# A change to a kernel

A Trainium2 kernel in raw Bass. Each change is traced through the code before it is run; then its result is given, and at the end why.

## The inputs

From the reference program:

~~~python
kernel_name = 'mk_hybrid_d1_jaxref_r8_3c020f'
~~~

The reference program's inputs, by name, type and shape:

~~~text
L0_attn_a_hidden_states: float32 [4, 512, 128]
L0_attn_a_rms1_w: float32 [128]
L0_attn_a_rms2_w: float32 [128]
L0_attn_a_in_proj_w: float32 [128, 512]
L0_attn_a_conv_w: float32 [256, 1, 4]
L0_attn_a_conv_b: float32 [256]
L0_attn_a_x_proj_w: float32 [256, 96]
L0_attn_a_dt_proj_w: float32 [64, 256]
L0_attn_a_dt_proj_b: float32 [256]
L0_attn_a_A_log: float32 [256, 16]
L0_attn_a_D_skip: float32 [256]
L0_attn_a_out_proj_w: float32 [256, 128]
L0_attn_a_router_w: float32 [128, 8]
L0_attn_a_Wg: float32 [8, 128, 512]
L0_attn_a_Wu: float32 [8, 128, 512]
L0_attn_a_Wd: float32 [8, 512, 128]
L0_attn_b_W_dq: float32 [64, 128]
L0_attn_b_W_uq: float32 [128, 64]
L0_attn_b_W_dkv: float32 [64, 128]
L0_attn_b_W_uk: float32 [128, 64]
L0_attn_b_W_uv: float32 [128, 64]
L0_attn_b_W_o: float32 [128, 128]
L0_ffn_w_gate: int32 [384, 128]
L0_ffn_w_up: int32 [384, 128]
L0_ffn_w_down: int32 [128, 384]
~~~

## The kernel

This version passes the check below. Parts that the changes do not touch are left out, as marked.

~~~python
from contextlib import ExitStack
import concourse.bass as bass
from concourse import mybir
F32 = mybir.dt.float32
BF16 = mybir.dt.bfloat16
I32 = mybir.dt.int32
U32 = mybir.dt.uint32
ALU = mybir.AluOpType
ACT = mybir.ActivationFunctionType
AX = mybir.AxisListType.X
P = 128
EPS = 1e-5
NEG = -1.0e38
class Chain:
    def __init__(self, eng, sem):
        self.eng, self.sem, self.n = eng, sem, 0
    def link(self, ins):
        self.n += 1
        ins.then_inc(self.sem, 1)
        self.eng.wait_ge(self.sem, self.n)
def build(nc, x_in, rms1_w, rms2_w, in_proj_w, conv_w, conv_b, x_proj_w, dt_proj_w, dt_proj_b,
          A_log, D_skip, out_proj_w, router_w, Wg, Wu, Wd, W_dq, W_uq, W_dkv, W_uk, W_uv, W_o,
          w_gate, w_up, w_down, out):
    NB, L, D = x_in.shape
    NT = NB * L // P
    TB = L // P
    DI = in_proj_w.shape[1] // 2
    CT = DI // P
    NS = A_log.shape[1]
# ... lines 30 to 36 left out
    NH, HS = 16, D // 16
    HG = 4
    HB = 2
    HL = HB * L
    QS = float(HS) ** -0.5
# ... lines 42 to 46 left out
    with ctx:
        def sb(name, shape, dt=F32):
            return ctx.enter_context(nc.sbuf_tensor(name, shape, dt))
        def sem(name):
            return ctx.enter_context(nc.semaphore(name))
        ps = ctx.enter_context(nc.psum_tensor("ps", [P, 8, 512], F32))
        def bank(k, n=1):
            return ps[:, k, :] if n == 1 else ps[:, k:k + n, :]
# ... lines 55 to 57 left out
        xT = sb("xT", [P, 2, L])
        stats = sb("stats", [P, NT, 6])
        mv = sb("mv", [P, NT, 2])
        small = sb("small", [P, 4, NT])
        ident = sb("ident", [P, P])
        cmask = sb("cmask", [P, L])
        identb = sb("identb", [P, P], BF16)
        kmask = sb("kmask", [P, P], BF16)
        neghalf = sb("neghalf", [P, NT])
        moew = sb("moew", [P, 2, 3, FF])
# ... lines 68 to 78 stand in the diff
        wtok = sb("wtok", [P, NT, NE])
        iota8 = sb("iota8", [P, NE])
        wqq = sb("wqq", [P, D])
        junk_r = sb("junk_r", [P, 2 * TB])
# ... lines 83 to 89 stand in the diff
            n = 1
            for s in shape:
                n *= s
            words = n if dt != BF16 else n // 2
            a = arena[:, at[0]:at[0] + words]
            at[0] += words
            assert at[0] <= ARENA, at[0]
            if dt != F32:
                a = a.bitcast(dt)
            names = " ".join(f"a{i}" for i in range(len(shape)))
            if len(shape) == 1:
                return a
            return a.rearrange(f"p ({names}) -> p {names}", **{f"a{i}": s for i, s in enumerate(shape)})
# ... lines 103 to 114 left out
        sel = carve([2 * NS, P], BF16)
# ... lines 116 to 124 left out
        bc3 = carve([HL], BF16)
# ... lines 126 to 131 left out
        at[0] = scan_from
        bs = carve([2, HL])
# ... lines 134 to 140 stand in the diff
        wflt = carve([3, HID])
        adq, auq, adkv, auk, auv, ao = (carve([P]) for _ in range(6))
# ... lines 143 to 145 left out
        hh = carve([2, FT, L])
        at[0] = 0
# ... lines 148 to 160 stand in the diff
        s_x = [sem(f"x_loaded{b}") for b in range(NB)]
        s_w = sem("mamba_weights_loaded")
# ... lines 163 to 171 left out
        s_wpc = sem("weight_prep_copied")
# ... lines 173 to 183 left out
        s_dts = sem("dt_ready")
        s_bc3 = sem("bc_split_ready")
# ... lines 186 to 191 stand in the diff
        s_dl = sem("delta_ready")
        s_dx = sem("dx_ready")
        s_bps = sem("b_broadcast_done")
        s_cps = sem("c_broadcast_done")
        s_bs = sem("b_copied")
# ... lines 197 to 199 left out
        s_hc = sem("hC_ready")
        s_ys = sem("y_summed")
# ... lines 202 to 226 left out
        s_fd = sem("ffn_down_done")
        s_fa = sem("ffn_added")
# ... lines 229 to 244 stand in the diff
        s_ot = sem("o_copied")
        s_ott = sem("o_transposed")
        s_ya = sem("attn_added")
        block = ctx.enter_context(nc.Block())
        def wait(eng, s, n):
            if not isinstance(n, int) or n > 0:
# ... lines 251 to 256 stand in the diff
                 (w2c[:, :], rms2_w.rearrange("(p o) -> p o", o=1)),
                 (ipw[:, :], in_proj_w), (dtw[0:RK, :], dt_proj_w), (rw[:, :], router_w),
# ... lines 259 to 261 left out
        for e in range(CT):
            rows = x_proj_w[e * P:e * P + P, :]
# ... lines 264 to 267 left out
        def turn(rows, cols=P):
# ... lines 269 to 272 left out
        for src, dst in ((0, wgT), (1, wuT), (2, None)):
# ... lines 274 to 278 left out
        prep += [(turn(QL), auq[:, 0:QL], ident[:], True, auqT[0:QL, :], 0),
                 (turn(P), ao[:, :], ident[:], True, aoT[:, :], 0),
                 (turn(P), adq[0:QL, :], auqT[0:QL, :], False, wqq[:], n0 + 1),
                 (turn(P), auqT[0:QL, :], adq[0:QL, :], False, aqqT[:, :], n0 + 1),
                 (turn(KVL), auk[:, 0:KVL], aqqT[:, :], False, akT[0:KVL, :], n0 + 4),
                 (turn(KVL), auv[:, 0:KVL], aoT[:, :], False, av[0:KVL, :], n0 + 2),
# ... lines 285 to 295 stand in the diff
            sp.sem_inc(s_acc, 2)
            for b in range(NB):
                sp.dma_start(x[:, tiles(b), :], xd[b]).then_inc(s_x[b], 16)
            for dst, src in (
# ... lines 300 to 304 left out
            ):
                sp.dma_start(dst, src).then_inc(s_aw, 16)
            with sp.Fori(0, NE // 2) as pair:
                e0 = pair * 2
                for k in range(2):
                    sp.wait_ge(s_dn, e0 * 4 + 4 * (k + 1))
                    e = e0 + k
                    for i, w in enumerate((Wg, Wu)):
                        sp.dma_start(moew[:, k, i, :],
# ... lines 314 to 319 stand in the diff
            sp.wait_ge(s_out, 16 * NB)
        @block.gpsimd
        def _(pool):
            G = nc.gpsimd
            ch = Chain(pool, s_pch)
            G.memset(ident[:], 0.0)
# ... lines 326 to 333 stand in the diff
            G.affine_select(out=cmask[:, L - P:L], in_=cmask[:, L - P:L], compare_op=ALU.is_ge, fill=NEG,
                            base=0, pattern=[[-1, P]], channel_multiplier=1)
            G.affine_select(out=kmask[:], in_=kmask[:], compare_op=ALU.is_ge, fill=NEG,
                            base=0, pattern=[[1, P]], channel_multiplier=-1)
            G.iota(iota8[:], pattern=[[1, NE]], base=0, channel_multiplier=0,
                   allow_small_or_imprecise_dtypes=True)
# ... lines 340 to 357 stand in the diff
                G.tensor_tensor(small[:, 2, col:col + width], small[:, src, col:col + width],
                                neghalf[:, col:col + width], ALU.pow).then_inc(s_rstd, 1)
            for h in range(HB):
                for c in range(HB):
                    b = HB * h + c
                    powers(5 * h + 2 * c + 1, TB * b, TB)
                    powers(5 * h + 2 * c + 2, TB * b, TB)
                for c in range(HB):
                    pool.wait_ge(s_dl, HB * h + c + 1)
                    G.tensor_tensor(dx[:, :, c * L:c * L + L], delta[:, :, c * L:c * L + L],
                                    xc[:, :, c * L:c * L + L], ALU.mult).then_inc(s_dx, 1)
                pool.wait_ge(s_dx, HB * h + HB)
                with pool.Fori(0, NS // 2) as pair:
                    n0 = pair * 2
                    for k in range(2):
                        n = n0 + (h * NS + k)
                        pool.wait_ge(s_bs, n + 1)
                        for e in range(CT):
                            pool.wait_ge(s_scan, 2 * n + e + 1)
# ... lines 377 to 385 stand in the diff
            ch = Chain(act, s_ach)
            for dst, src in loads:
                act.dma_start(dst, src).then_inc(s_w, 16)
            S.preload_act_table(ACT.Exp)
            act.wait_ge(s_w, 16 * len(loads))
            S.activation(aneg[:, :, :], aneg[:, :, :], ACT.Exp).then_inc(s_aexp, 1)
            act.wait_ge(s_aw, 16 * 9)
            S.copy(wflt[:, :, :], wint[:, :, :]).then_inc(s_wflt, 1)
            for h in range(HB):
                for c in range(HB):
                    b = HB * h + c
                    act.wait_ge(s_tr, b + 1)
                    S.activation(xT[:, c, :], bank(c), ACT.Copy, scale=w1c[:, 0:1]).then_inc(s_xT, 1)
                for c in range(HB):
                    b = HB * h + c
                    banks = ((2, 3, 4, 5), (6, 7, 0, 1))[c]
                    for e in range(CT):
                        act.wait_ge(s_ip, 4 * b + e + 1)
                        S.copy(xip[:, c, e, 4:4 + L], bank(banks[e])).then_inc(s_xi, 1)
                    for e in range(CT):
                        act.wait_ge(s_ip, 4 * b + 2 + e + 1)
                        S.activation(zs[:, e, c * L:c * L + L], bank(banks[2 + e]), ACT.Silu).then_inc(s_zs, 1)
                for c in range(HB):
                    b = HB * h + c
                    for e in range(CT):
                        act.wait_ge(s_cv, 2 * b + e + 1)
                        S.activation(xc[:, e, c * L:c * L + L], bank((2, 6)[c] + e), ACT.Silu,
                                     bias=convb[:, e:e + 1]).then_inc(s_xc, 1)
# ... lines 414 to 437 left out
                for c in range(HB):
                    b = HB * h + c
                    act.wait_ge(s_tr2, b + 1)
                    S.activation(h2T[:, b, :], bank(6 + c), ACT.Copy, scale=w2c[:, 0:1]).then_inc(s_h2T, 1)
                act.wait_ge(s_rx, h + 1)
                S.activation(small_r(h), small_r(h), ACT.Exp).then_inc(s_re, 1)
            act.wait_ge(s_wt, HB)
            S.preload_act_table(ACT.Silu)
            with act.Fori(0, NE // 2) as pair:
                e0 = pair * 2
                for j in range(2 * NB):
                    for f in range(FT):
# ... lines 450 to 452 left out
                        S.activation(sg[:, f % 2, :], bank(f % 2), ACT.Silu).then_inc(s_sg, 1)
            def ffn(p):
                for b in range(NB):
                    q = p * NB + b
                    act.wait_ge(s_ft, q + 1)
                    S.copy(xT[:, b % 2, :], bank(6 + b % 2)).then_inc(s_fxT, 1)
                    for f in range(HT):
                        m = q * HT + f
                        act.wait_ge(s_fg, m + 1)
                        wait(act, s_fh, m - 1)
                        S.activation(fsg[:, m % 2, :], bank(m % 2), ACT.Silu, scale=DQ).then_inc(s_fs, 1)
            ffn(0)
# ... lines 465 to 504 stand in the diff
            V = nc.vector
            ch = Chain(dve, s_dch)
            count = {"var": 0}
            def moments(src, b, n=TB):
# ... lines 509 to 515 left out
            def power(n):
                count["var"] += 1
                n.then_inc(s_var, 1)
                dve.wait_ge(s_rstd, count["var"])
# ... lines 520 to 527 left out
            V.tensor_copy(identb[:], ident[:])
            V.tensor_copy(sel[:, :, :], selr[:, :].unsqueeze(2).to_broadcast([P, 2 * NS, P]))
            for e in range(CT):
                for k in range(DC):
                    V.tensor_scalar(convd[:, e, k, :], ident[:], convw[:, e, k:k + 1], None, ALU.mult)
                last = V.tensor_scalar(dskd[:, e, :], ident[:], dsk[:, e:e + 1], None, ALU.mult)
# ... lines 534 to 549 stand in the diff
                    sl = slice(TB * b, TB * b + TB)
                    dve.wait_ge(s_x[b], 16)
                    moments(x, b)
                    power(V.tensor_scalar(small[:, 1, sl], mv[:, sl, 1], EPS, None, ALU.add))
# ... lines 554 to 566 left out
                for c in range(HB):
                    b = HB * h + c
                    cs = slice(c * L, c * L + L)
                    src = ps[0:96, (5, 1)[c], :]
# ... lines 571 to 577 left out
                for c in range(HB):
# ... lines 579 to 583 left out
                    V.scalar_tensor_tensor(u[:, c, :, :], v[:, c, :, :], -1.0, v[:, c, :, :],
                                           ALU.mult, ALU.min).then_inc(s_v, 1)
                for c in range(HB):
                    b = HB * h + c
                    dve.wait_ge(s_u, b + 1)
                    V.scalar_tensor_tensor(delta[:, :, c * L:c * L + L], v[:, c, :, :], 0.0, u[:, c, :, :],
                                           ALU.max, ALU.add).then_inc(s_dl, 1)
# ... lines 591 to 594 left out
                with dve.Fori(0, NS // 2) as pair:
                    n0 = pair * 2
                    for k in range(2):
                        n = n0 + (h * NS + k)
                        for e in range(CT):
                            dve.wait_ge(s_da, 2 * n + e + 1)
                            dve.wait_ge(s_dbx, 2 * n + e + 5)
                            dve.wait_ge(s_hc, 2 * n + e + 1)
                            V.tensor_tensor_scan(hst[:, e, :], dA[:, k, e, :], dBx[:, k, e, :], 0.0,
                                                 ALU.mult, ALU.add).then_inc(s_scan, 1)
                        dve.wait_ge(s_cps, n + 1)
# ... lines 606 to 616 stand in the diff
                    b = HB * h + c
                    dve.wait_ge(s_op, b + 1)
                    V.tensor_tensor(r[:, tiles(b), :], bank(4 + c).rearrange("p (j d) -> p j d", j=TB),
                                    r[:, tiles(b), :], ALU.add).then_inc(s_r, 1)
                dve.wait_ge(s_r, HB * h + HB)
                sl = slice(2 * TB * h, 2 * TB * h + 2 * TB)
# ... lines 623 to 637 left out
                V.tensor_tensor(sc, lg, m8.unsqueeze(2).to_broadcast([P, NTH, NE]), ALU.subtract).then_inc(s_rx, 1)
# ... lines 639 to 655 left out
            with dve.Fori(0, NE // 2) as pair:
# ... lines 657 to 664 left out
                def add(j):
# ... lines 666 to 680 left out
            def layernorm(b, k, done):
                sl = slice(TB * b, TB * b + TB)
# ... lines 683 to 688 left out
            def ffn(p):
                def head(b):
                    if p == 0:
                        ch.link(V.tensor_tensor(x[:, tiles(b), :], x[:, tiles(b), :], r[:, tiles(b), :], ALU.add))
                    else:
                        dve.wait_ge(s_ya, TB * (b + 1))
                    wait(dve, s_ft, p * NB + b - 1)
                    layernorm(b, b % 2, s_fn)
                def hid(b, f):
# ... lines 698 to 700 left out
                    if f == 0:
                        wait(dve, s_fd, p * NB + b - 1)
                    V.tensor_tensor(fhh[:, b % 2, f, :], fsg[:, m % 2, :], bank(2 + m % 2), ALU.mult).then_inc(s_fh, 1)
                def add(b):
                    q = p * NB + b
                    dve.wait_ge(s_fd, q + 1)
                    V.scalar_tensor_tensor(x[:, tiles(b), :], bank(4 + b % 2).rearrange("p (j d) -> p j d", j=TB),
                                           DQ * DQ, x[:, tiles(b), :], ALU.mult, ALU.add).then_inc(s_fa, 1)
                head(0)
                for b in range(NB):
                    if b + 1 < NB:
                        head(b + 1)
                    for f in range(HT):
                        hid(b, f)
                        if f == 1 and b:
                            add(b - 1)
# ... lines 717 to 766 stand in the diff
            T = nc.tensor
            def mm(o, l, rr, start=True, stop=True):
                return T.matmul(o, l, rr, start=start, stop=stop)
            pe.wait_ge(s_const, 2)
            pe.wait_ge(s_wflt, 1)
            pe.wait_ge(s_aw, 16 * 9)
# ... lines 773 to 779 stand in the diff
                    pe.wait_ge(s_rx, h)
                for c in range(HB):
                    b = HB * h + c
                    pe.wait_ge(s_nb, b + 1)
                    for j in range(TB):
                        last = T.transpose(ps[:, c, j * P:j * P + P], nb[:, c, j, :], ident[:])
                    last.then_inc(s_tr, 1)
                pe.wait_ge(s_xT, HB * h + HB)
                for c in range(HB):
                    banks = ((2, 3, 4, 5), (6, 7, 0, 1))[c]
                    for m in range(4):
                        mm(bank(banks[m]), ipw[:, m * P:m * P + P], xT[:, c, :]).then_inc(s_ip, 1)
# ... lines 792 to 812 left out
                for c in range(HB):
                    b = HB * h + c
                    pe.wait_ge(s_dts, b + 1)
                    for e in range(CT):
                        mm(bank((2, 6)[c] + e), dtw[0:RK, e * P:e * P + P], dts[0:RK, c, :]).then_inc(s_dtp, 1)
                pe.wait_ge(s_v, HB * h + HB)
                pe.wait_ge(s_bc3, HB * h + HB)
# ... lines 820 to 853 stand in the diff
                        for e in range(CT):
                            last = mm(ps[:, 4 + c, j * P:j * P + P], zs[:, e, c * L + j * P:c * L + j * P + P],
# ... lines 856 to 897 left out
            def ffn(p):
# ... lines 899 to 905 left out
                def gate_up(b, f):
                    m = (p * NB + b) * HT + f
                    wait(pe, s_fh, m - 1)
                    mm(bank(m % 2), wgT[:, f * P:f * P + P], xT[:, b % 2, :]).then_inc(s_fg, 1)
                    mm(bank(2 + m % 2), wuT[:, f * P:f * P + P], xT[:, b % 2, :]).then_inc(s_fu, 1)
                def down(b):
                    q = p * NB + b
                    pe.wait_ge(s_fh, q * HT + HT)
                    wait(pe, s_fa, q - 1)
# ... lines 915 to 927 left out
                            down(b - 1)
# ... lines 929 to 1017 stand in the diff
_INS = ["L0_attn_a_" + n for n in _INS] + ["L0_attn_b_" + n for n in
# ... lines 1019 to 1021 left out
def kernel(**inputs):
# ... lines 1023 to 1027 left out
    arrays, args = {}, []
    for name in _INS:
        a = _np.ascontiguousarray(inputs[name])
        arrays[f"in_{name}"] = a
        args.append(nc.dram_tensor(f"in_{name}", a.shape, _mybir.dt.from_np(a.dtype), kind="ExternalInput").ap())
# ... lines 1033 to 1036 left out
~~~

## The check

Each version is built for the chip and then run in the instruction-level simulator with its race detector on. The run must end, and the outputs must be finite and agree with the reference within bounds. A version can fail by a data race, a semaphore race, a deadlock, NaN or inf, wrong values, a read of memory that it has not written, or a refusal by the build. The simulator fills memory that was never written with NaN and refuses most reads of bytes that still belong to an earlier tile.

## Change 1, to the kernel above

~~~diff
--- before.py
+++ after.py
@@ -68,11 +68,8 @@
         wgT = sb("wgT", [P, HID])
         wuT = sb("wuT", [P, HID])
         wdT = sb("wdT", [P, HT, D])
-        wqm = sb("wqm", [P, HG, D])
         mT = sb("mT", [P, D])
         vx = sb("vx", [P, D])
-        hmask = sb("hmask", [P, HG])
-        hone = sb("hone", [P, HG])
         w1c = sb("w1c", [P, 1])
         w2c = sb("w2c", [P, 1])
         rw = sb("rw", [P, NE])
@@ -83,7 +80,7 @@
         rmax = sb("rmax", [P, 2 * TB, 8])
         ridx = sb("ridx", [P, 2 * TB, 8], U32)
         req = sb("req", [P, 2, 2 * TB, NE])
-        ARENA = 35 * 1024
+        ARENA = 38 * 1024
         arena = sb("arena", [P, ARENA])
         at = [0]
         def carve(shape, dt=F32):
@@ -134,7 +131,7 @@
         dA = carve([2, CT, HL])
         dBx = carve([2, CT, HL])
         hst = carve([CT, HL])
-        hC = carve([CT, HL])
+        hC = carve([2, CT, HL])
         assert v_to <= at[0]
         at[0] = scan_from
         wint = carve([3, HID], I32)
@@ -148,13 +145,20 @@
         fsg = carve([2, L])
         fhh = carve([2, HT, L])
         at[0] = 0
-        qm = carve([HG, L])
-        qa = carve([2, HG, L])
-        km = carve([2, HG, L])
-        vv = carve([2, TB, NH, 32])
-        pt = carve([2, HG, L])
-        ot = carve([HG, L])
-        zm = carve([TB, HG, P])
+        QR = 7 * HS
+        MR = QR + 3
+        qq = carve([NB, NH // 2, L], BF16)
+        kk = carve([NB, NH // 2, L], BF16)
+        vv = carve([NB, TB, NH, 32])
+        pt = carve([2, 4, L])
+        ot = carve([4, L])
+        qp = carve([2, 3, L], BF16)
+        qr = carve([2, L])
+        nm = carve([2, TB, 2, NH // 2])
+        nr = carve([2, TB, 2, NH // 2])
+        m3 = carve([2, TB, 2, 3, NH // 2], BF16)
+        mrow = carve([2, L], BF16)
+        onesr = carve([NH // 2, L], BF16)
         junk = carve([2, L])
         rs = carve([TB, NH])
         yn = carve([TB, D])
@@ -186,6 +190,8 @@
         s_dtp = sem("dt_proj_done")
         s_v = sem("softplus_input_ready")
         s_aexp = sem("exp_A_ready")
+        s_ones = sem("ones_placed")
+        s_vv1 = sem("values_cleared")
         s_vv0 = sem("attn_buffers_cleared")
         s_rs = sem("reciprocal_sum_ready")
         s_u = sem("softplus_log_ready")
@@ -229,16 +235,19 @@
         s_an = sem("attn_normalised")
         s_at = sem("attn_transposed")
         s_axT = sem("attn_xT_ready")
-        s_aq = sem("attn_q_done")
-        s_ak = sem("attn_k_done")
+        s_aq = sem("attn_qk_done")
         s_av = sem("attn_v_done")
-        s_qm = sem("q_masked")
-        s_km = sem("k_masked")
+        s_qh = sem("first_part_ready")
+        s_qr = sem("rest_ready")
+        s_qp = sem("parts_ready")
+        s_qk = [[sem(f"{w}_rows_placed{b}") for w in "qk"] for b in range(NB)]
         s_vv = sem("v_ready")
         s_s1 = sem("scores_q_major")
         s_mx = sem("row_max_ready")
-        s_zq = sem("q_with_max_done")
-        s_qa = sem("q_with_max_ready")
+        s_m3 = sem("max_parts_ready")
+        s_mt = sem("max_transposed")
+        s_mr = sem("max_rows_ready")
+        s_mp = [sem(f"max_rows_placed{b}") for b in range(NB)]
         s_s2 = sem("scores_k_major")
         s_ex = sem("exp_done")
         s_pv = sem("pv_done")
@@ -251,6 +260,7 @@
                 eng.wait_ge(s, n)
         def tiles(b):
             return slice(TB * b, TB * b + TB)
+        max_rows = bank(7).bitcast(BF16)[0:3 * NH, 0:L]
         def small_r(h):
             return wtok[:, 2 * TB * h:2 * TB * h + 2 * TB, :]
         loads = [(w1c[:, :], rms1_w.rearrange("(p o) -> p o", o=1)),
@@ -285,11 +295,30 @@
                  (turn(P), adkv[0:KVL, :], akT[0:KVL, :], False, mT[:], n0 + 5),
                  (turn(P), adkv[0:KVL, :], av[0:KVL, :], False, vx[:], n0 + 6)]
         NPREP = len(prep)
+        PAIRS, UNITS, LAG = NH // 2, (NH // 4) * TB, 2
+        steps = [("project", 0), ("project", 1)]
+        for a in range(NB * PAIRS + PAIRS + LAG):
+            b, j = divmod(a, PAIRS)
+            if b < NB:
+                steps.append(("maxima", b, j))
+                if j == PAIRS - 1:
+                    steps.append(("place_max", b))
+                if j == 3 and b + 2 < NB:
+                    steps.append(("project", b + 2))
+            for c in (2 * (a - PAIRS - LAG), 2 * (a - PAIRS - LAG) + 1):
+                if 0 <= c < NB * UNITS:
+                    steps.append(("unit", c))
+                    if c % UNITS == UNITS - 1:
+                        steps.append(("finish", c // UNITS))
+        def attend(**parts):
+            for name, *args in steps:
+                if name in parts:
+                    parts[name](*args)
         @block.sync
         def _(sp):
             sp.sem_inc(s_dbx, 4)
             sp.sem_inc(s_scan, 4)
-            sp.sem_inc(s_ys, 2)
+            sp.sem_inc(s_ys, 4)
             sp.sem_inc(s_hc, 2)
             sp.sem_inc(s_hm, 2)
             sp.sem_inc(s_dn, 8)
@@ -314,6 +343,23 @@
                                      w[bass.ds(e, 1), :, :].rearrange("e p f -> (e p) f")).then_inc(s_mw[k], 16)
                     sp.dma_start(moew[:, k, 2, :].rearrange("p (t d) -> p t d", t=FT),
                                  Wd[bass.ds(e, 1), :, :].rearrange("e (t p) d -> p (e t) d", p=P)).then_inc(s_mw[k], 16)
+            sp.wait_ge(s_vv0, 2)
+            for b in range(NB):
+                for r in range(2):
+                    sp.dma_start(kk[64 * r + QR:64 * r + MR, b, :, :], onesr[0:3, :, :]).then_inc(s_ones, 16)
+            def project(b):
+                for w, (dst, parts) in enumerate(((qq, (0, 0, 1, 0, 2, 1, 1)), (kk, (0, 1, 0, 2, 0, 1, 2)))):
+                    sp.wait_ge(s_qp, 2 * (2 * b + w) + 2)
+                    for n, part in enumerate(parts):
+                        for r in range(2):
+                            sp.dma_start(dst[64 * r + HS * n:64 * r + HS * n + HS, b, :, :],
+                                         qp[64 * r:64 * r + 64, w, part, :]).then_inc(s_qk[b][w], 16)
+            def place_max(b):
+                sp.wait_ge(s_mr, b + 1)
+                for r in range(2):
+                    sp.dma_start(qq[64 * r + QR:64 * r + MR, b, :, :],
+                                 mrow[3 * PAIRS * r:3 * PAIRS * (r + 1), b % 2, :]).then_inc(s_mp[b], 16)
+            attend(project=project, place_max=place_max)
             for b in range(NB):
                 sp.wait_ge(s_fa, NB + b + 1)
                 sp.dma_start(od[b], x[:, tiles(b), :]).then_inc(s_out, 16)
@@ -326,8 +372,6 @@
             G.memset(selr[:, :], 0.0)
             G.memset(cmask[:], 0.0)
             G.memset(kmask[:], 0.0)
-            G.memset(hmask[:], 0.0)
-            G.memset(hone[:], 0.0)
             ch.link(G.memset(neghalf[:], -0.5))
             G.affine_select(out=ident[:], in_=ident[:], compare_op=ALU.not_equal, fill=1.0, base=0,
                             pattern=[[-1, P]], channel_multiplier=1).then_inc(s_const, 1)
@@ -340,18 +384,6 @@
             for q in range(3):
                 ch.link(G.affine_select(out=selr[:, :], in_=selr[:, :], compare_op=ALU.not_equal, fill=1.0,
                                         base=-2 * NS * q, pattern=[[-1, 2 * NS]], channel_multiplier=1))
-            for g in range(4):
-                sl = slice(32 * g, 32 * g + 32)
-                ch.link(G.memset(hmask[sl, :], 1.0))
-                ch.link(G.affine_select(out=hmask[sl, :], in_=hmask[sl, :], compare_op=ALU.is_ge, fill=0.0,
-                                        base=0, pattern=[[-HS, HG]], channel_multiplier=1))
-                ch.link(G.affine_select(out=hmask[sl, :], in_=hmask[sl, :], compare_op=ALU.is_ge, fill=0.0,
-                                        base=HS - 1, pattern=[[HS, HG]], channel_multiplier=-1))
-                ch.link(G.affine_select(out=hone[sl, 0:HG - 1], in_=hone[sl, 0:HG - 1], compare_op=ALU.not_equal,
-                                        fill=1.0, base=-HS, pattern=[[-HS, HG - 1]], channel_multiplier=1))
-                ch.link(G.affine_select(out=hone[sl, HG - 1:HG], in_=hone[sl, HG - 1:HG],
-                                        compare_op=ALU.not_equal, fill=1.0, base=0,
-                                        pattern=[[-HS, 1]], channel_multiplier=1))
             pool.sem_inc(s_const, 1)
             def powers(n, col, width, src=1):
                 pool.wait_ge(s_var, n)
@@ -377,9 +409,32 @@
                             G.tensor_tensor(dBx[:, k, e, :], dx[:, e, :], bs[:, k, :],
                                             ALU.mult).then_inc(s_dbx, 1)
                 powers(5 * h + 5, 2 * TB * h, 2 * TB)
-            for p in range(3):
+            def ffn_powers(p):
                 for b in range(NB):
                     powers(5 * HB + NB * p + b + 1, TB * b, TB)
+            ffn_powers(0)
+            def project(b):
+                powers(5 * HB + NB + b + 1, TB * b, TB)
+                for w in range(2):
+                    n = 2 * b + w
+                    pool.wait_ge(s_qr, n + 1)
+                    if b:
+                        pool.wait_ge(s_qk[b - 1][w], 16 * 14)
+                    G.tensor_copy(qp[:, w, 1, :], qr[:, w, :]).then_inc(s_qp, 1)
+                    pool.wait_ge(s_qp, 2 * n + 1)
+                    G.tensor_tensor(qp[:, w, 2, :], qr[:, w, :], qp[:, w, 1, :], ALU.subtract).then_inc(s_qp, 1)
+            def place_max(b):
+                k = b % 2
+                pool.wait_ge(s_mx, (b + 1) * NH * TB)
+                wait(pool, s_mt, b - 1)
+                src, rest = nm[:, k, :, :, :], nr[:, k, :, :, :]
+                first, second, third = (m3[:, k, :, :, c, :] for c in range(3))
+                ch.link(G.tensor_copy(first, src))
+                ch.link(G.tensor_tensor(rest, src, first, ALU.subtract))
+                ch.link(G.tensor_copy(second, rest))
+                G.tensor_tensor(third, rest, second, ALU.subtract).then_inc(s_m3, 1)
+            attend(project=project, place_max=place_max)
+            ffn_powers(2)
         @block.scalar
         def _(act):
             S = nc.scalar
@@ -465,40 +520,33 @@
             def project(b):
                 act.wait_ge(s_at, b + 1)
                 S.copy(xT[:, b % 2, :], bank(7)).then_inc(s_axT, 1)
-                act.wait_ge(s_aq, b + 1)
-                for i in range(HG):
-                    S.activation(qm[:, i, :], bank(7), ACT.Copy, scale=hmask[:, i:i + 1]).then_inc(s_qm, 1)
-                act.wait_ge(s_ak, b + 1)
-                for i in range(HG):
-                    S.activation(km[:, b % 2, i, :], bank(7), ACT.Identity, scale=hmask[:, i:i + 1],
-                                 bias=hone[:, i:i + 1]).then_inc(s_km, 1)
+                for w in range(2):
+                    act.wait_ge(s_aq, 2 * b + w + 1)
+                    if b:
+                        act.wait_ge(s_qk[b - 1][w], 16 * 14)
+                    S.copy(qp[:, w, 0, :], bank(7)).then_inc(s_qh, 1)
                 act.wait_ge(s_av, b + 1)
-                S.copy(vv[:, b % 2, :, :, 0:HS], bank(7).rearrange("p (t h d) -> p t h d", t=TB, d=HS)).then_inc(s_vv, 1)
-            def with_max(b):
-                for i in range(HG):
-                    act.wait_ge(s_zq, HG * b + i + 1)
-                    S.copy(qa[:, b % 2, i, :], bank(7)).then_inc(s_qa, 1)
-            def exps(b, i):
-                for kt in range(TB):
-                    m = (b * HG + i) * TB + kt
-                    if m >= 2:
-                        act.wait_ge(s_pv, m - 1)
-                    for g in range(4):
-                        act.wait_ge(s_s2, 4 * m + g + 1)
-                        S.activation(pt[:, kt % 2, g, kt * P:L], ps[:, g, kt * P:L], ACT.Exp).then_inc(s_ex, 1)
-                act.wait_ge(s_pv, (b * HG + i + 1) * TB)
-                wait(act, s_ott, b * TB if i == 0 else 0)
-                S.copy(ot[:, i, :], bank(6)).then_inc(s_ot, 1)
+                S.copy(vv[:, b, :, :, 0:HS], bank(7).rearrange("p (t h d) -> p t h d", t=TB, d=HS)).then_inc(s_vv, 1)
+            def place_max(b):
+                act.wait_ge(s_mt, b + 1)
+                if b >= 2:
+                    act.wait_ge(s_mp[b - 2], 32)
+                S.copy(mrow[0:3 * NH, b % 2, :], max_rows).then_inc(s_mr, 1)
+            def unit(c):
+                kt = c % TB
+                wait(act, s_pv, c - 1)
+                for q in range(2):
+                    act.wait_ge(s_s2, 2 * c + q + 1)
+                    S.activation(pt[:, c % 2, 2 * q:2 * q + 2, kt * P:L], ps[:, 2 * q:2 * q + 2, kt * P:L],
+                                 ACT.Exp).then_inc(s_ex, 1)
+                if kt == TB - 1:
+                    b, n = c // UNITS, c // TB
+                    act.wait_ge(s_pv, c + 1)
+                    wait(act, s_ott, b * TB)
+                    S.copy(ot[:, n % 4, :], bank(6)).then_inc(s_ot, 1)
             act.wait_ge(s_fa, NB)
-            project(0)
-            with_max(0)
-            for b in range(NB):
-                if b + 1 < NB:
-                    project(b + 1)
-                for i in range(HG):
-                    exps(b, i)
-                if b + 1 < NB:
-                    with_max(b + 1)
+            act.wait_ge(s_vv0, 2)
+            attend(project=project, place_max=place_max, unit=unit)
             ffn(1)
         @block.vector
         def _(dve):
@@ -534,16 +582,13 @@
             last.then_inc(s_dconst, 1)
             for n, (src, _, _, _, dst, _) in enumerate(prep):
                 dve.wait_ge(s_wp, n + 1)
-                if n == NPREP - 2:
-                    V.tensor_scalar(dst, src, QS, None, ALU.mult).then_inc(s_wpc, 1)
+                if n in (NPREP - 2, NPREP - 6):
+                    V.tensor_scalar(dst.rearrange("p (r d j) -> p j r d", r=2, d=HS),
+                                    src.rearrange("p (j r d) -> p j r d", r=2, d=HS),
+                                    QS if n == NPREP - 2 else 1.0,
+                                    None, ALU.mult).then_inc(s_wpc, 1)
                 else:
                     V.tensor_copy(dst, src).then_inc(s_wpc, 1)
-            V.memset(wqm[:, :, :], 0.0).then_inc(s_wpc, 1)
-            dve.wait_ge(s_wpc, NPREP + 1)
-            for i in range(HG):
-                V.tensor_copy(wqm[:, i, :].rearrange("p (g w) -> p g w", w=32)[:, :, HS * i:HS * i + HS],
-                              wqq[:].rearrange("p (g w) -> p g w", w=32)[:, :, HS * i:HS * i + HS]
-                              ).then_inc(s_wpc, 1)
             for h in range(HB):
                 for c in range(HB):
                     b = HB * h + c
@@ -606,11 +651,11 @@
                         for e in range(CT):
                             dve.wait_ge(s_scan, 2 * n + e + 5)
                             dve.wait_ge(s_ys, 2 * n + e + 1)
-                            V.tensor_tensor(hC[:, e, :].rearrange("p (c l) -> p c l", c=HB),
+                            V.tensor_tensor(hC[:, k, e, :].rearrange("p (c l) -> p c l", c=HB),
                                             hst[:, e, :].rearrange("p (c l) -> p c l", c=HB),
                                             bank(4, 2), ALU.mult).then_inc(s_hc, 1)
                 for e in range(CT):
-                    dve.wait_ge(s_ys, 2 * NS * (h + 1) + e + 1)
+                    dve.wait_ge(s_ys, 2 * NS * (h + 1) + e + 3)
                     V.tensor_tensor(zs[:, e, :].rearrange("p (c l) -> p c l", c=HB), bank(2 * e, 2),
                                     zs[:, e, :].rearrange("p (c l) -> p c l", c=HB), ALU.mult).then_inc(s_yg, 1)
                 for c in range(HB):
@@ -717,50 +762,41 @@
                 add(NB - 1)
             ffn(0)
             dve.wait_ge(s_fa, NB)
-            V.memset(vv[:, :, :, :, :], 0.0)
-            ch.link(V.memset(zm[:, :, :, :], 0.0))
-            for k in range(2):
-                last = V.memset(vv[:, k, :, :, HS:HS + 1], 1.0)
-            last.then_inc(s_vv0, 1)
-            def norm(b):
+            last = V.memset(vv[:, :, :, :, :].rearrange("p b t h w -> p (b t h) w"), 0.0)
+            V.memset(onesr[:, :, :], 1.0).then_inc(s_vv0, 1)
+            last.then_inc(s_vv1, 1)
+            dve.wait_ge(s_vv1, 1)
+            V.memset(vv[:, :, :, :, :].rearrange("p b t h w -> p (b t h) w")[:, :, HS:HS + 1], 1.0).then_inc(s_vv0, 1)
+            def project(b):
                 wait(dve, s_at, b - 1)
                 layernorm(b, b % 2, s_an)
-            def maxima(b, i):
+                for w in range(2):
+                    dve.wait_ge(s_qh, 2 * b + w + 1)
+                    wait(dve, s_qp, 2 * (2 * b + w - 2) + 2)
+                    V.tensor_tensor(qr[:, w, :], bank(7), qp[:, w, 0, :], ALU.subtract).then_inc(s_qr, 1)
+            def maxima(b, j):
                 for qt in range(TB):
-                    for g in range(4):
-                        m = ((b * HG + i) * TB + qt) * 4 + g
-                        w = (qt + 1) * P
+                    w = (qt + 1) * P
+                    for r in range(2):
+                        m = ((b * PAIRS + j) * TB + qt) * 2 + r
                         dve.wait_ge(s_s1, m + 1)
-                        if b and i == 0 and qt == 0 and g == 0:
-                            dve.wait_ge(s_zq, HG * b)
-                        col = 32 * g + HS * ((i + 1) % HG)
+                        if b >= 2 and m % (2 * PAIRS * TB) == 0:
+                            dve.wait_ge(s_m3, b - 1)
                         wait(dve, s_mx, m - 1)
-                        V.tensor_tensor_reduce(out=junk[:, m % 2, 0:w], in0=ps[:, 4 + m % 2, 0:w], in1=cmask[:, L - w:L],
-                                               scale=-1.0, scalar=3.0e38, op0=ALU.add, op1=ALU.min,
-                                               accum_out=zm[:, qt, i, col:col + 1]).then_inc(s_mx, 1)
+                        V.tensor_tensor_reduce(out=junk[:, m % 2, 0:w], in0=ps[:, 4 + m % 2, 0:w],
+                                               in1=cmask[:, L - w:L], scale=-1.0, scalar=3.0e38,
+                                               op0=ALU.add, op1=ALU.min,
+                                               accum_out=nm[:, b % 2, qt, r, j:j + 1]).then_inc(s_mx, 1)
             def finish(b):
                 for qt in range(TB):
                     dve.wait_ge(s_ott, b * TB + qt + 1)
-                    o4 = bank(7).rearrange("p (i g w) -> p i g w", i=HG, g=4)
-                    V.reciprocal(rs[:, qt, :].rearrange("p (i g) -> p i g", i=HG), o4[:, :, :, HS]).then_inc(s_rs, 1)
+                    o = bank(7).rearrange("p (h w) -> p h w", w=32)
+                    V.reciprocal(rs[:, qt, :], o[:, :, HS]).then_inc(s_rs, 1)
                     dve.wait_ge(s_rs, b * TB + qt + 1)
-                    yv = yn[:, qt, :].rearrange("p (g i d) -> p i g d", g=4, i=HG)
-                    for i in range(HG):
-                        last = V.tensor_tensor(
-                            yv[:, i, :, :], o4[:, i, :, 0:HS],
-                            rs[:, qt, HG * i:HG * i + HG].unsqueeze(2).to_broadcast([P, 4, HS]), ALU.mult)
-                    ch.link(last)
+                    ch.link(V.tensor_tensor(yn[:, qt, :].rearrange("p (h d) -> p h d", d=HS), o[:, :, 0:HS],
+                                            rs[:, qt, :].unsqueeze(2).to_broadcast([P, NH, HS]), ALU.mult))
                     V.tensor_tensor(x[:, TB * b + qt, :], x[:, TB * b + qt, :], yn[:, qt, :], ALU.add).then_inc(s_ya, 1)
-            norm(0)
-            for i in range(HG):
-                maxima(0, i)
-            for b in range(NB):
-                if b + 1 < NB:
-                    norm(b + 1)
-                for i in range(HG):
-                    if b + 1 < NB:
-                        maxima(b + 1, i)
-                finish(b)
+            attend(project=project, maxima=maxima, finish=finish)
             ffn(1)
         @block.tensor
         def _(pe):
@@ -773,7 +809,7 @@
             for n, (o, l, rr, turned, _, need) in enumerate(prep):
                 wait(pe, s_wpc, max(need, n - 7))
                 (T.transpose(o, l, rr) if turned else mm(o, l, rr)).then_inc(s_wp, 1)
-            pe.wait_ge(s_wpc, NPREP + 1 + HG)
+            pe.wait_ge(s_wpc, NPREP)
             pe.wait_ge(s_dconst, 1)
             for h in range(HB):
                 if h:
@@ -820,34 +856,42 @@
                 for e in range(CT):
                     for c in range(HB):
                         mm(bank(2 * e + c), dskd[:, e, :], xc[:, e, c * L:c * L + L], stop=False)
-                def broadcast(bk, row, done):
+                def ysum(k, e, stop):
                     for c in range(HB):
-                        last = mm(bank(bk + c), sel[0:96, row, :], bc3[0:96, c * L:c * L + L])
-                    last.then_inc(done, 1)
-                def ysum(e, stop):
+                        last = mm(bank(2 * e + c), ident[:], hC[:, k, e, c * L:c * L + L], start=False, stop=stop)
+                    last.then_inc(s_ys, 1)
+                def row(n):
+                    return sel[0:96, bass.ds(n, 1), :].rearrange("p o q -> p (o q)")
+                def spread_b(n):
+                    pe.wait_ge(s_bs, n + h * NS)
                     for c in range(HB):
-                        last = mm(bank(2 * e + c), ident[:], hC[:, e, c * L:c * L + L], start=False, stop=stop)
-                    last.then_inc(s_ys, 1)
-                broadcast(6, 0, s_bps)
-                broadcast(4, NS, s_cps)
-                with pe.Fori(1, NS, 1) as n:
+                        last = mm(bank(6 + c), row(n), bc3[0:96, c * L:c * L + L])
+                    last.then_inc(s_bps, 1)
+                def state(n, k):
                     gn = n + h * NS
-                    pe.wait_ge(s_bs, gn)
-                    for c in range(HB):
-                        last = mm(bank(6 + c), sel[0:96, bass.ds(n, 1), :].rearrange("p o q -> p (o q)"),
-                                  bc3[0:96, c * L:c * L + L])
-                    last.then_inc(s_bps, 1)
-                    pe.wait_ge(s_hc, 2 * gn + 1)
-                    ysum(0, False)
                     pe.wait_ge(s_hc, 2 * gn + 2)
                     for c in range(HB):
-                        last = mm(bank(4 + c), sel[0:96, bass.ds(n + NS, 1), :].rearrange("p o q -> p (o q)"),
-                                  bc3[0:96, c * L:c * L + L])
+                        last = mm(bank(4 + c), row(n + NS), bc3[0:96, c * L:c * L + L])
                     last.then_inc(s_cps, 1)
-                    ysum(1, False)
+                    for e in range(CT):
+                        ysum(1 - k, e, False)
+                for bk, r0, done in ((6, 0, s_bps), (4, NS, s_cps)):
+                    for c in range(HB):
+                        last = mm(bank(bk + c), sel[0:96, r0, :], bc3[0:96, c * L:c * L + L])
+                    last.then_inc(done, 1)
+                spread_b(1)
+                spread_b(2)
+                state(1, 1)
+                with pe.Fori(1, NS // 2 - 1) as pair:
+                    for k in range(2):
+                        spread_b(pair * 2 + k + 1)
+                        state(pair * 2 + k, k)
+                spread_b(NS - 1)
+                state(NS - 2, 0)
+                state(NS - 1, 1)
+                pe.wait_ge(s_hc, 2 * NS * (h + 1) + 2)
                 for e in range(CT):
-                    pe.wait_ge(s_hc, 2 * NS * (h + 1) + 1 + e)
-                    ysum(e, True)
+                    ysum(1, e, True)
                 pe.wait_ge(s_yg, 2 * h + 2)
                 for c in range(HB):
                     for j in range(TB):
@@ -929,89 +973,81 @@
                 down(NB - 1)
             ffn(0)
             pe.wait_ge(s_fa, NB)
+            bank7_read = [None]
+            def bank7(reader, count):
+                if bank7_read[0]:
+                    for s, n in bank7_read[0]:
+                        pe.wait_ge(s, n)
+                bank7_read[0] = list(zip(reader, count))
             def project(b):
                 pe.wait_ge(s_an, b + 1)
-                wait(pe, s_qa, HG * b)
-                wait(pe, s_ya, TB * (b - 1))
+                bank7((s_axT,), (b + 1,))
                 for j in range(TB):
                     last = T.transpose(ps[:, 7, j * P:j * P + P], nb[:, b % 2, j, :], ident[:])
                 last.then_inc(s_at, 1)
-                pe.wait_ge(s_axT, b + 1)
-                mm(bank(7), wqq[:], xT[:, b % 2, :]).then_inc(s_aq, 1)
-                pe.wait_ge(s_qm, HG * b + HG)
-                mm(bank(7), mT[:], xT[:, b % 2, :]).then_inc(s_ak, 1)
-                pe.wait_ge(s_km, HG * b + HG)
+                for w, weight in enumerate((wqq, mT)):
+                    bank7((s_qh, s_qr), (2 * b + w + 1,) * 2)
+                    mm(bank(7), weight[:], xT[:, b % 2, :]).then_inc(s_aq, 1)
+                bank7((s_vv,), (b + 1,))
                 for j in range(TB):
                     last = mm(ps[:, 7, j * P:j * P + P], xT[:, b % 2, j * P:j * P + P], vx[:])
                 last.then_inc(s_av, 1)
-            def query_major(b, i):
+            def maxima(b, j):
+                if j == 0:
+                    for w in range(2):
+                        pe.wait_ge(s_qk[b][w], 16 * 14)
                 for qt in range(TB):
-                    for g in range(4):
-                        m = ((b * HG + i) * TB + qt) * 4 + g
-                        gs = slice(32 * g, 32 * g + 32)
+                    for r in range(2):
+                        m = ((b * PAIRS + j) * TB + qt) * 2 + r
+                        rows = slice(64 * r, 64 * r + QR)
                         wait(pe, s_mx, m - 1)
-                        mm(ps[:, 4 + m % 2, 0:(qt + 1) * P], qm[gs, i, qt * P:qt * P + P],
-                           km[gs, b % 2, i, 0:(qt + 1) * P]).then_inc(s_s1, 1)
-            def with_max(b):
-                pe.wait_ge(s_mx, (b + 1) * HG * TB * 4)
-                pe.wait_ge(s_vv, b + 1)
-                for i in range(HG):
-                    wait(pe, s_qa, HG * b + i)
-                    mm(bank(7), wqm[:, i, :], xT[:, b % 2, :], stop=False)
-                    for qt in range(TB):
-                        last = mm(ps[:, 7, qt * P:qt * P + P], zm[:, qt, i, :], ident[:], start=False,
-                                  stop=(qt == TB - 1))
-                    last.then_inc(s_zq, 1)
-            def key_major(b, i):
-                def scores(kt):
-                    m = (b * HG + i) * TB + kt
-                    for g in range(4):
-                        gs = slice(32 * g, 32 * g + 32)
-                        wait(pe, s_ex, 4 * (m - 1) + g + 1)
-                        mm(ps[:, g, kt * P:L], km[gs, b % 2, i, kt * P:kt * P + P],
-                           qa[gs, b % 2, i, kt * P:L], stop=False)
-                    for g in range(4):
-                        mm(ps[:, g, kt * P:kt * P + P], identb[:], kmask[:], start=False).then_inc(s_s2, 1)
-                def values(kt):
-                    m = (b * HG + i) * TB + kt
-                    pe.wait_ge(s_ex, 4 * (m + 1))
-                    if kt == 0:
-                        wait(pe, s_ot, b * HG + i)
-                    for g in range(4):
-                        last = mm(ps[32 * g:32 * g + 32, 6, kt * P:L], vv[:, b % 2, kt, HG * g + i, :],
-                                  pt[:, kt % 2, g, kt * P:L], start=(kt == 0), stop=(kt == TB - 1))
-                    last.then_inc(s_pv, 1)
-                scores(0)
-                for kt in range(TB):
-                    if kt + 1 < TB:
-                        scores(kt + 1)
-                    values(kt)
+                        mm(ps[:, 4 + m % 2, 0:(qt + 1) * P], qq[rows, b, j, qt * P:qt * P + P],
+                           kk[rows, b, j, 0:(qt + 1) * P]).then_inc(s_s1, 1)
+            def place_max(b):
+                pe.wait_ge(s_m3, b + 1)
+                bank7((s_mr,), (b + 1,))
+                for qt in range(TB):
+                    last = T.transpose(max_rows[:, qt * P:qt * P + P],
+                                       m3[:, b % 2, qt, :, :, :].rearrange("p r c j -> p (r c j)"), identb[:])
+                last.then_inc(s_mt, 1)
+            def scores(c):
+                b, u, kt = c // UNITS, c // TB % 4, c % TB
+                if c % UNITS == 0:
+                    pe.wait_ge(s_mp[b], 32)
+                for q in range(2):
+                    wait(pe, s_ex, 2 * (c - 1) + q + 1)
+                    for r in range(2):
+                        rows = slice(64 * r, 64 * r + MR)
+                        mm(ps[:, 2 * q + r, kt * P:L], kk[rows, b, 2 * u + q, kt * P:kt * P + P],
+                           qq[rows, b, 2 * u + q, kt * P:L], stop=False)
+                    for r in range(2):
+                        last = mm(ps[:, 2 * q + r, kt * P:kt * P + P], identb[:], kmask[:], start=False)
+                    last.then_inc(s_s2, 1)
+            def values(c):
+                b, u, kt = c // UNITS, c // TB % 4, c % TB
+                pe.wait_ge(s_ex, 2 * c + 2)
+                if kt == 0:
+                    wait(pe, s_ot, c // TB)
+                for g in range(4):
+                    last = mm(ps[32 * g:32 * g + 32, 6, kt * P:L], vv[:, b, kt, 4 * u + g, :],
+                              pt[:, c % 2, g, kt * P:L], start=(kt == 0), stop=(kt == TB - 1))
+                last.then_inc(s_pv, 1)
+            def unit(c):
+                if c % UNITS == 0:
+                    scores(c)
+                if c % UNITS != UNITS - 1:
+                    scores(c + 1)
+                values(c)
             def finish(b):
-                pe.wait_ge(s_ot, HG * (b + 1))
+                pe.wait_ge(s_ot, 4 * (b + 1))
                 for qt in range(TB):
-                    wait(pe, s_ya, b * TB + qt)
-                    if qt == 0:
-                        wait(pe, s_vv, min(b + 2, NB))
-                    for i in range(HG):
-                        last = T.transpose(ps[:, 7, i * P:i * P + P], ot[:, i, qt * P:qt * P + P], ident[:])
+                    bank7((s_ya,), (b * TB + qt + 1,))
+                    for u in range(4):
+                        last = T.transpose(ps[:, 7, u * P:u * P + P], ot[:, u, qt * P:qt * P + P], ident[:])
                     last.then_inc(s_ott, 1)
-            pe.wait_ge(s_vv0, 1)
-            project(0)
-            for i in range(HG):
-                query_major(0, i)
-            with_max(0)
-            for b in range(NB):
-                if b + 1 < NB:
-                    project(b + 1)
-                pe.wait_ge(s_qa, HG * (b + 1))
-                for i in range(HG):
-                    if b + 1 < NB:
-                        query_major(b + 1, i)
-                    key_major(b, i)
-                finish(b)
-                if b + 1 < NB:
-                    pe.wait_ge(s_ya, TB * (b + 1))
-                    with_max(b + 1)
+            pe.wait_ge(s_vv0, 2)
+            pe.wait_ge(s_ones, 16 * 2 * NB)
+            attend(project=project, maxima=maxima, place_max=place_max, unit=unit, finish=finish)
             ffn(1)
 _INS = ["hidden_states", "rms1_w", "rms2_w", "in_proj_w", "conv_w", "conv_b", "x_proj_w", "dt_proj_w",
         "dt_proj_b", "A_log", "D_skip", "out_proj_w", "router_w", "Wg", "Wu", "Wd"]
~~~

### Trace

1. Hunks in order, with D=128, HS=8, NH=16, L=512, TB=4, NB=4 as the shapes imply.
- `wqm`, `hmask`, `hone` go; the arena becomes 38*1024 words.
- `hC` gets two slots.
- The attention carve is new: `qq`, `kk`, `vv`, `pt`, `ot`, `qp`, `qr`, `nm`, `nr`, `m3`, `mrow`, `onesr`.
- Semaphores `s_ones`, `s_vv1`, `s_qh`, `s_qr`, `s_qp`, `s_qk`, `s_m3`, `s_mt`, `s_mr`, `s_mp` are new; `max_rows` is bank 7 seen as BF16.
- A `steps` list is shared by all engines; `s_ys` is preset to 4.
- SP gets DMAs for ones, parts and max rows.
- Pool loses the mask setup and gets the splitting.
- ACT, DVE and PE attention are rewritten; weight columns are permuted in `prep`.
- PE's B broadcasts in the scan (`spread_b`) run one step ahead.

2. Space. Words: qq, kk and vv 8192 each, 24576; pt 4096, ot 2048, qp 1536, qr 1024, nm and nr 256, m3 192, mrow 512, onesr 2048, junk 1024, rs 64, yn 512. Sum 37888, limit 38912; `yn` is the last carve. It fits. The arena grows 12 KiB per partition and about 2 KiB goes; the whole SBUF sum needs left-out allocations.

3. Scan on PE, NS=16 taken. Before the loop: `spread_b(1)`, `spread_b(2)`, `state(1, 1)`. `Fori(1, 7)`: pair 1 does spread 3, state 2, spread 4, state 3; pair 6 does spread 13, state 12, spread 14, state 13. The tail does spread 15, state 14, state 15. Every index appears once, and each k is the parity of its n.

4. Is `hC[k]` overwritten before it is summed? DVE waits `s_ys >= 2 * n + e + 1`. With preset 4, n=0 and n=1 pass; n=2 needs 5 and 6, the two sums of n=0 from `ysum(1 - k, e, False)` in state 1. In the other direction, state n waits `s_hc >= 2 * gn + 2`; with preset 2 that means both products of n-1 are done, so banks 4 and 5 are free and slot 1-k is full. At the end `s_ys` is 36; the gates want 35 and 36. At h=1, n=16 wants 33 and 34, already met. Closed.

5. Can spread n+1 ahead of state n deadlock? `s_bs >= n+1` needs copy n, whose broadcast was issued earlier. Pool's use of older slots depends on scans at least two back, and DVE's `s_cps` for those was posted by earlier states. No cycle shows in the printed lines; ACT's part is left out.

6. Permuted weights. Counting from the end of `prep`: vx is -1, mT -2, av -3, akT -4, aqqT -5, wqq -6. So `(NPREP - 2, NPREP - 6)` names mT and wqq, and QS stays on mT. Head 2j+r, feature d goes to column 64r+8d+j. The DMA source `qp[64r:64r+64]` runs d, j, l, matching destination `[8, 8, 512]`. The two sides differ in rank but both have 32768 elements, and each takes partitions from dim 0 alone, as the Trainium skill's DMA page requires. Whether the builder accepts unequal shapes is not shown.

7. The `project` handshake, b=0. PE transposes to bank 7; ACT copies xT; `bank7` waits `s_axT` 1 before `mm(bank(7), weight...)`. ACT copies part 0 and posts `s_qh`; DVE waits for it, then reads bank 7, so the two readers do not collide; PE waits both `s_qh` and `s_qr` before the next write. Pool writes parts 1 and 2; SP waits `s_qp` 2, then 4. At b=1 ACT and Pool wait `s_qk[0][w] >= 224`, and 7 parts times 2 halves times 16 is 224, the full count. `qr` at b=1 waits `s_qp >= 2*w + 2`, Pool's last read of it. Closed.

8. Pool rstd order. DVE calls `power` for ffn(0), four projects, then ffn(1); Pool serves `ffn_powers(0)`, four `powers(5 * HB + NB + b + 1)`, `ffn_powers(2)`. The counts agree.

9. Maxima. m parity equals r, so the two 64-row tiles use banks 4 and 5. The PSUM page warns that different row tiles may not write one bank together; `wait(pe, s_mx, m - 1)` also orders reuse. Operands have 56 rows at base 0 or 64, all covered by seven placements of 8. `nm[b % 2]` at b=2 waits `s_m3 >= 1`.

10. Max rows. Pool waits 64 maxima per b, and its dependent splits are linked. PE transposes `[128, 48]` BF16 with `identb` into `max_rows[:, qt*128...]`: unit step, even runs on 4-byte starts, so the transpose page's pairing lands each element properly. Row order r, c, j matches `mrow[24r:24r+24]` to rows 56..58. ACT's reuse of `mrow` at b=2 waits `s_mp[0]` 32. PE waits `s_mp[b]` 32 before scores. Rows 59..63 are never read.

11. Ones. DVE posts `s_vv0` after `onesr` and after the ones column, which itself waits `s_vv1`. SP waits 2, and PE waits `s_ones` 128 for eight DMAs. ACT also waits `s_vv0` 2 before writing into `vv`. All of it follows `s_fa` NB, so the ffn overlay is dead.

12. Units. Bank 2q+r holds pair 2u+q, half r, so head 4u+g, as `vv[:, b, kt, 4 * u + g, :]` expects. Scores c+1 wait `s_ex >= 2c+q+1`, so ACT has left those two banks. Could two row tiles share a bank? r=0 and r=1 go to different banks, and the mask matmul uses all 128 rows, overlapping both row groups. `pt[c % 2]` waits `s_pv >= c-1`, the values of c-2. At kt=3 ACT waits `s_pv >= c+1` after its exps; PE's `scores(c + 1)` needs only those exps, then `values(c)` posts. No cycle. Bank 6 waits `s_ot >= c//4`.

13. Schedule. Units start at a=10, place_max(0) at a=7, finish(0) at a=17; the last units 62 and 63 fall at a=41, inside `range(42)`. Each engine walks the same list, and PE's lookahead stops at a batch's end, so `finish` cannot pass it. `s_vv` is met for every b at the next `bank7` call, before its units.

14. Finish. `bank7((s_ya,), ...)` makes PE wait the previous tile's add, which follows both DVE reads. `o` in head order equals 4u+g. `ot` reuse waits `s_ott >= 4b`. ffn(1) starts on DVE after the last add, and PE's own `s_ot` and `s_ex` waits free banks 0-3 and 6.

15. Removed Pool links: `kmask` and `iota8` are still followed by linked `selr` selects before `pool.sem_inc(s_const, 1)`, and each Q7 core runs in order, so their completion follows.

16. Weighing: no fault was found. The riskiest new access is the partition-reshaping DMA into `qq`/`kk` read by PE, closed by `pe.wait_ge(s_qk[b][w], 16 * 14)`. What remains open is the unseen SBUF total and the builder's view of unequal DMA shapes. The forecast is a pass.

Verdict before the run: it passes the check (chance of passing: 77 in 100).

### Result

The version passed the check.

## Why change 1 passed

A near version failed with a semaphore race:

~~~text
SemaphoreRace: Activation (I-968) waits for semaphore $182 qk_rows_placed0 >= 224, which can be met by SP (I-115) (incremented it to 16), SP (I-116) (incremented it to 32), SP (I-117) (incremented it to 48), SP (I-118) (incremented it to 64), SP (I-119) (incremented it to 80), SP (I-120) (incremented it to 96), SP (I-121) (incremented it to 112), SP (I-122) (incremented it to 128), SP (I-123) (incremented it to 144), SP (I-124) (incremented it to 160), SP (I-125) (incremented it to 176), SP (I-126) (incremented it to 192), SP (I-127) (incremented it to 208), SP (I-128) (incremented it to 224) and also by SP (I-119) (incremented it to 80), SP (I-120) (incremented it to 96), SP (I-121) (increm [cut]
~~~

From that version to this one:

~~~diff
--- before.py
+++ after.py
@@ -241,5 +241,5 @@
         s_qr = sem("rest_ready")
         s_qp = sem("parts_ready")
-        s_qk = [sem(f"qk_rows_placed{b}") for b in range(NB)]
+        s_qk = [[sem(f"{w}_rows_placed{b}") for w in "qk"] for b in range(NB)]
         s_vv = sem("v_ready")
         s_s1 = sem("scores_q_major")
@@ -354,5 +354,5 @@
                         for r in range(2):
                             sp.dma_start(dst[64 * r + HS * n:64 * r + HS * n + HS, b, :, :],
-                                         qp[64 * r:64 * r + 64, w, part, :]).then_inc(s_qk[b], 16)
+                                         qp[64 * r:64 * r + 64, w, part, :]).then_inc(s_qk[b][w], 16)
             def place_max(b):
                 sp.wait_ge(s_mr, b + 1)
@@ -420,5 +420,5 @@
                     pool.wait_ge(s_qr, n + 1)
                     if b:
-                        pool.wait_ge(s_qk[b - 1], 16 * 14 * (w + 1))
+                        pool.wait_ge(s_qk[b - 1][w], 16 * 14)
                     G.tensor_copy(qp[:, w, 1, :], qr[:, w, :]).then_inc(s_qp, 1)
                     pool.wait_ge(s_qp, 2 * n + 1)
@@ -524,5 +524,5 @@
                     act.wait_ge(s_aq, 2 * b + w + 1)
                     if b:
-                        act.wait_ge(s_qk[b - 1], 16 * 14 * (w + 1))
+                        act.wait_ge(s_qk[b - 1][w], 16 * 14)
                     S.copy(qp[:, w, 0, :], bank(7)).then_inc(s_qh, 1)
                 act.wait_ge(s_av, b + 1)
@@ -995,5 +995,6 @@
             def maxima(b, j):
                 if j == 0:
-                    pe.wait_ge(s_qk[b], 16 * 28)
+                    for w in range(2):
+                        pe.wait_ge(s_qk[b][w], 16 * 14)
                 for qt in range(TB):
                     for r in range(2):
~~~

The place most likely to break is the reuse of `qp`. For b of 1 and more, ACT rewrites `qp[:, w, 0, :]` and Pool rewrites `qp[:, w, 1, :]` and `qp[:, w, 2, :]`, which 14 DMAs per w of the previous batch read. The line that keeps it right is `act.wait_ge(s_qk[b - 1][w], 16 * 14)`, with its Pool twin: one semaphore per batch and w, and 224 is its whole count (7 parts, 2 halves, 16 each).

The near version let both w share `s_qk[b]`, with 28 DMAs and a wait at `16 * 14 * (w + 1)`. SP issues the second fourteen after a wait on `s_qp` only, with nothing waiting for the first fourteen to land. The message says so: ACT's wait for 224 on `qk_rows_placed0` can be met by I-115 to I-128, and also by a set beginning at I-119 (the text is cut). The w=0 wait could therefore pass with early w=0 DMAs still reading `qp`.

The rule is in the message and in the Trainium skill's DMA page: DMAs in flight that share a semaphore can fill a count before an earlier one has landed. Here the wait asks for every increment the semaphore gets, so no other set can meet it.

On a chip. No chip run of this version is shown, and a pass in the simulator leaves that open.

The trace in hindsight. The forecast was right. Step 7 decided it: "7 parts times 2 halves times 16 is 224, the full count". It did not say that an intermediate count on a shared semaphore would be the fault.

Step 15 holds, though it leaves its rule unnamed: `ch.link` waits for the `selr` select's own increment, which by the GPSIMD page comes when all eight cores are done, and each core starts N+1 after its share of N, so the unlinked `kmask` select and `iota8` are done on every core by then.

Steps 2 and 6 left the SBUF total and unequal DMA shapes open; the pass settles both for build and simulator. Step 5 rested on left-out ACT lines.

To carry over. When several DMAs in flight increment one semaphore, check that every increment a wait does not count is ordered after that wait or after the increments it counts, or give each group that is waited for separately its own semaphore.
